# A change to a kernel

A Trainium2 kernel in raw Bass. Each change is traced through the code before it is run; then its result is given, and at the end why.

## The inputs

The reference program's inputs, by name, type and shape:

~~~text
x: float32 [64, 128, 256]
adj: float32 [64, 128, 128]
L0_gnn_Wq: float32 [256, 256]
L0_gnn_bq: float32 [256]
L0_gnn_Wk: float32 [256, 256]
L0_gnn_bk: float32 [256]
L0_gnn_Wv: float32 [256, 256]
L0_gnn_bv: float32 [256]
L0_gnn_Wo: float32 [256, 256]
L0_gnn_bo: float32 [256]
L0_gnn_g1: float32 [256]
L0_gnn_b1: float32 [256]
L0_gnn_g2: float32 [256]
L0_gnn_b2: float32 [256]
L0_gnn_Wf1: float32 [256, 1024]
L0_gnn_bf1: float32 [1024]
L0_gnn_Wf2: float32 [1024, 256]
L0_gnn_bf2: float32 [256]
L1_gnn_W1: float32 [256, 256]
L1_gnn_a_src1: float32 [8, 32]
L1_gnn_a_dst1: float32 [8, 32]
L1_gnn_g1: float32 [256]
L1_gnn_b1: float32 [256]
L1_gnn_W2: float32 [256, 256]
L1_gnn_a_src2: float32 [1, 256]
L1_gnn_a_dst2: float32 [1, 256]
L1_gnn_g2: float32 [256]
L1_gnn_b2: float32 [256]
~~~

## The kernel

This version passes the check below. Parts that the changes do not touch are left out, as marked.

~~~python
from contextlib import ExitStack
import concourse.bass as bass
from concourse import mybir
F32 = mybir.dt.float32
F32R = mybir.dt.float32r
ALU = mybir.AluOpType
ACT = mybir.ActivationFunctionType
AX = mybir.AxisListType.X
P = 128
D = 256
KT = D // P
G = 4
W4 = G * P
H = 8
HD = D // H
HA = HD + 1
FF = 4 * D
FT = FF // P
LOGIT_SCALE = HD ** -0.5
# ... lines 20 to 28 left out
def wait_for(eng, sem, value):
    if isinstance(value, int) and value <= 0:
        return
    eng.wait_ge(sem, value)
def build(nc, x, adj, wq, bq, wk, bk, wv, bv, wo, bo, g1, b1, g2, b2, wf1, bf1, wf2, bf2,
          w1, as1, ad1, lg1, lb1, w2, as2, ad2, lg2, lb2, out):
    NG = x.shape[0]
    NC = NG // G
    assert x.shape[1:] == (P, D) and NC >= 4 and NC % 2 == 0
    ctx = ExitStack()
    with ctx:
        def sb(name, shape, dt=F32):
            return ctx.enter_context(nc.sbuf_tensor(name, shape, dt))
        def sem(name):
            return ctx.enter_context(nc.semaphore(name))
        def psum(name):
            return ctx.enter_context(nc.psum_tensor(name, [P, 512], F32))
# ... lines 46 to 48 left out
        ident = sb("ident", [P, P])
# ... lines 50 to 54 left out
        for name, kt, n in (("wq", KT, D), ("wk", KT, D), ("wv", KT, D), ("wf1", KT, FF),
                            ("wf2", FT, D), ("w1", KT, D), ("w2", KT, D), ("wst1", KT, P), ("wst2", KT, P)):
# ... lines 57 to 73 left out
        half_row = sb("half_row", [P, 2])
# ... lines 75 to 80 left out
        xn = sb("xn", [P, G, D])
        xh = sb("xh", [P, KT, W4], F32R)
        xl = sb("xl", [P, KT, W4], F32R)
        REGION = 58 * 1024
        base_of_region = (nc.sbuf_base + 31) // 32 * 32
        sb("region", [P, REGION // 4 + 8])
        def overlay(base, limit):
            at = [base]
            def alloc(name, shape, dt=F32):
                t = nc.alloc_sbuf_tensor_at(name, shape, dt, offset=at[0])
                n = 4
                for d in shape[1:]:
                    n *= d
                at[0] += (n + 31) // 32 * 32
                assert at[0] <= limit, name
                return t
            return alloc
        o = overlay(base_of_x + NG * D * 2, base_of_x + NG * D * 4)
# ... lines 99 to 102 left out
        o = overlay(base_of_x + 3 * G * D * 4, base_of_x + NG * D * 2)
        scaled = {"wf1": o("wf1_g", [P, KT, FF]), "w1": o("w1_g", [P, KT, D]), "w2": o("w2_g", [P, KT, D])}
        prod = o("prod", [P, KT, D])
        wa = o("wa", [P, 2, 2, KT, H])
        wag = o("wag", [P, 2, 2, KT, H])
# ... lines 108 to 112 left out
        o = overlay(base_of_region, base_of_region + REGION)
        q_sb = [o(f"q{r}", [P, 2, W4]) for r in range(2)]
        k_sb = [o(f"k{r}", [P, 2, W4]) for r in range(2)]
        v_sb = [o(f"v{r}", [P, G * H * HA]) for r in range(2)]
        ft_sb = [o(f"ft{r}", [P, G, P]) for r in range(2)]
        e_sb = o("e_sb", [P, 2 * H, P])
        pt_sb = [o(f"pt_sb{r}", [P, 2 * H, P]) for r in range(2)]
        att = o("att", [P, D])
        att_t = o("att_t", [P, D])
        nmx = o("nmx", [P, 2 * H])
        rsum = o("rsum", [P, H])
        rinv = o("rinv", [P, H])
        b_wide = [o(f"b_wide{n}", [P, KT, P]) for n in range(3)]
        o = overlay(base_of_region, base_of_region + REGION)
        gh = o("gh", [P, FT, W4], F32R)
# ... lines 128 to 144 stand in the diff
        row_e = o("row_e", [P, W4])
        row_c = [o(f"row_c{r}", [P, W4]) for r in range(2)]
        inv = [o(f"inv{r}", [P, W4]) for r in range(2)]
        atc = o("atc", [P, G, D])
        crec = o("crec", [P, G, H])
        xhd = [xh, o("xh2", [P, KT, W4], F32R)]
        xld = [xl, o("xl2", [P, KT, W4], F32R)]
        CA, CB, CC, CD = 0, NC, 2 * NC, 3 * NC
        F = [psum("F0"), psum("F1")]
        BK = ctx.enter_context(nc.psum_tensor("BK", [P, 6, 512], F32))
        LE = BK[:, 0:4, :].rearrange("p r (q n) -> p r q n", n=P)
        O_ps = BK[:, 4, 0:H * HA].rearrange("p (h c) -> p h c", c=HA)
        D_O = (3, 4, 3, 4)
        ROW = {CC: F[1], CD: BK[:, 5, :]}
        def head_out(bank, h):
            return BK[:, bank, h * HA:h * HA + AVW]
        def head_in(t, g, h):
            return t[:, (g * H + h) * HA:(g * H + h) * HA + AVW]
        AT_ps = BK[:, 4, 0:D]
        WO_ps = BK[:, 5, 0:D]
# ... lines 165 to 173 left out
        ln_st, ln_mv, ln_ve, ln_rs, ln_xn, ln_t, ln_xh, ln_xl = (
            sem(n) for n in ("ln_st", "ln_mv", "ln_ve", "ln_rs", "ln_xn", "ln_t", "ln_xh", "ln_xl"))
# ... lines 176 to 187 left out
        c_gt, c_st_done, c_rows, c_rb, c_bqt, c_bq, c_h, c_hb, c_one, c_zero = (
            sem(n) for n in ("c_gt", "c_st_done", "c_rows", "c_rb", "c_bqt", "c_bq", "c_h", "c_hb", "c_one", "c_zero"))
        c_rp, c_lo, c_tms, c_ex = sem("c_rp"), sem("c_lo"), sem("c_tms"), sem("c_ex")
        c_pp, c_o, c_ev, c_rec, c_att, c_x = (sem(n) for n in ("c_pp", "c_o", "c_ev", "c_rec", "c_att", "c_x"))
        r_mn, r_far, r_sh, r_e, r_c, r_t, r_q = (sem(n) for n in ("r_mn", "r_far", "r_sh", "r_e", "r_c", "r_t", "r_q"))
        r_inv = [sem("r_inv0"), sem("r_inv1")]
# ... lines 194 to 196 left out
        EPS = {CA: eps_l0, CB: eps_l0, CC: eps_l1, CD: eps_l1}
        def nm_count(c, first):
            return c if first == CA else c - (CC - NC)
# ... lines 200 to 211 left out
        def hb_view(par, layer):
            if layer == 0:
                return hb[par][:, 0:G * H * HA].rearrange("p (g h c) -> p g h c", g=G, h=H)
# ... lines 215 to 223 left out
        def _(dve):
            def stats(c, i, g):
                dve.bn_stats(st[:, g, :], xs(i, g)).then_inc(ln_st, 1)
            def aggr(c):
                for g in range(G):
                    dve.bn_aggr(mv[:, g, :], st[:, g, :]).then_inc(ln_mv, 1)
            def normalise(c, i, graphs=range(G)):
                dve.wait_ge(ln_rs, c + 1)
                wait_for(dve, ln_t, c * KT)
                for g in graphs:
                    dve.tensor_scalar(xn[:, g, :], xs(i, g), mv[:, g, 0:1], rstd[:, g:g + 1],
                                      ALU.subtract, ALU.mult).then_inc(ln_xn, 1)
            def ln_lo(c):
                for kt in range(KT):
                    dve.wait_ge(ln_xh, c * KT + kt + 1)
                    dve.tensor_tensor(xl[:, kt, :], F[kt][:], xh[:, kt, :].bitcast(F32), ALU.subtract).then_inc(ln_xl, 1)
# ... lines 240 to 245 left out
            def split(name, gain_at):
                hi, lo, w = whl[name][0], whl[name][1], stage[name]
                kts = w.shape[1]
                for kt in range(kts):
                    if gain_at is None:
                        done(dve.tensor_copy(hi[:, kt, :], w[:, kt, :]))
                    else:
                        done(dve.tensor_scalar(hi[:, kt, :], w[:, kt, :], cols[:, gain_at + kt:gain_at + kt + 1], None, ALU.mult))
                settle()
                for kt in range(kts):
                    if gain_at is None:
                        done(dve.tensor_tensor(lo[:, kt, :], w[:, kt, :], hi[:, kt, :].bitcast(F32), ALU.subtract))
                    else:
                        done(dve.scalar_tensor_tensor(out=lo[:, kt, :], in0=w[:, kt, :], scalar=cols[:, gain_at + kt:gain_at + kt + 1],
                                                      in1=hi[:, kt, :].bitcast(F32), op0=ALU.mult, op1=ALU.subtract))
# ... lines 261 to 269 left out
            aggr(0)
# ... lines 271 to 351 left out
            def setup_biases():
                dve.wait_ge(setup_pe, 2)
                done(dve.tensor_tensor(bo_bc[:], BK[:, 3, 0:D], bo_bc[:], ALU.add))
                done(dve.tensor_tensor(bcol[:, 6:14], BK[:, 4, 6:14], cols[:, 14:22], ALU.add))
                done(dve.tensor_scalar(cb[0][:], marks[:, 6:7], FACTOR_SHIFT, None, ALU.mult))
                settle()
                done(dve.scalar_tensor_tensor(out=cb[0][:], in0=BK[:, 4, 14:15], scalar=-0.8, in1=cb[0][:], op0=ALU.mult, op1=ALU.add))
                done(dve.tensor_tensor(cb[1][:], BK[0:ROWS, 4, 15:16], scl[:], ALU.mult))
                done(dve.tensor_copy(c1_bc[:], BK[:, 5, 0:D]))
                done(dve.tensor_copy(c2_bc[:], BK[:, 5, D:2 * D]))
                setup_at["all"] = steps[0]
            def a_ft_out(i, par):
                dve.wait_ge(a_et, i + 1)
                f = ft_sb[par][:].rearrange("p g n -> p (g n)")
                dve.scalar_tensor_tensor(out=f, in0=F[0][:], scalar=1.0 / 3.0, in1=f, op0=ALU.add, op1=ALU.mult).then_inc(a_ft, 1)
            def a_max(sp, half):
                if half == 0:
                    dve.wait_ge(a_l, sp + 1)
                dve.tensor_reduce(nmx[:, half * H:(half + 1) * H].rearrange("p (r q) -> p r q", r=2), LE[:, 2 * half:2 * half + 2],
                                  AX, ALU.max, negate=True).then_inc(a_nm, 1)
            def a_pt_out(sp, par, pp, r):
                dve.wait_ge(a_tt, sp * 4 + (r + 1))
                f = ft_sb[par][:, 2 * pp:2 * pp + 2, :].unsqueeze(2).to_broadcast([P, 2, KT, P])
                dve.tensor_tensor(pt_sb[pp][:, 4 * r:4 * r + 4, :].rearrange("p (g t) n -> p g t n", t=KT),
                                  LE[:, r].rearrange("p (g t) n -> p g t n", t=KT), f, ALU.mult).then_inc(a_pt, 1)
            def a_norm(s):
# ... lines 378 to 383 left out
                dve.tensor_tensor(att[:].rearrange("p (h d) -> p h d", d=HD), O_ps[:, :, 0:HD],
                                  rinv[:].unsqueeze(2).to_broadcast([P, H, HD]), ALU.mult).then_inc(a_att, 1)
# ... lines 386 to 389 left out
            def a_stats(i, half, par, graphs):
                final = isinstance(i, int) and i == NC - 1
# ... lines 392 to 400 left out
            def a_step(i, half, par):
                first, tail = (isinstance(i, int) and i == n for n in (0, NC))
                for pp in range(2):
                    s, sp = i * G + (2 * pp - G), i * 2 + (pp - 2)
                    back = not (isinstance(s, int) and s < 2)
                    old = not (isinstance(s, int) and s < 3)
# ... lines 407 to 436 left out
                    if pp == 0 and not tail:
                        aggr(i + CA + 1)
# ... lines 439 to 447 left out
            def b_step(i, half, par):
                final = isinstance(i, int) and i == NC - 1
                nxt = 0 if final else i + 1
                for f in range(FT):
# ... lines 452 to 454 left out
                    dve.tensor_tensor(gl[:, f, :], gf[f % 2][:], gh[:, f, :].bitcast(F32), ALU.subtract).then_inc(b_gl, 1)
# ... lines 456 to 460 left out
                    if f == 2:
                        aggr(i + CB + 1)
# ... lines 463 to 465 left out
                for g in range(G):
                    dve.wait_ge(b_o, i * G + g + 1)
                    dve.wait_ge(b_xb, i * G + g + 1)
                    dve.tensor_tensor(xs(i, g), BK[:, 4 + g % 2, 0:D], xs(i, g), ALU.add).then_inc(b_x, 1)
            chunks(dve, b_step)
            def rows_max(i):
                dve.wait_ge(c_st_done, i + NC + 1)
                dve.tensor_reduce(tmx[:], ROW[CD][TROW:TROW + 24, :].rearrange("p (g n) -> p g n", n=P), AX, ALU.max).then_inc(c_rows, 1)
            def rows_cap(i):
                dve.wait_ge(c_ex, i + 1)
                dve.tensor_scalar(rb[0:ROWS, :], rb[0:ROWS, :], ROW_LIMIT, None, ALU.min).then_inc(c_rb, 1)
            def row_minima(i):
                dve.wait_ge(c_st_done, i + 1)
                dve.tensor_reduce(row_mn[:], ROW[CC][:].rearrange("p (g n) -> p g n", n=P), AX, ALU.min).then_inc(r_mn, 1)
            def row_shifts(i):
                dve.wait_ge(r_far, i + 1)
                dve.wait_ge(r_mn, i + 1)
                dve.scalar_tensor_tensor(out=row_sh[:], in0=row_mn[:], scalar=own_row[:, 0:1], in1=far_mx[:],
                                         op0=ALU.mult, op1=ALU.add).then_inc(r_sh, 1)
            def row_limits(i, par):
# ... lines 486 to 499 stand in the diff
                                  ALU.mult).then_inc(c_hb, 1)
            def far_stats(i):
                c = i + CC + 2
                wraps = isinstance(i, int) and i >= NC - 2
                nxt = i + 2 - NC if wraps else i + 2
                dve.wait_ge(ln_mv, c * G)
                if wraps:
                    dve.wait_ge(c_x, C_START + (nxt + 1) * G)
                for g in range(G):
                    stats(c, nxt, g)
# ... lines 510 to 521 stand in the diff
                wait_for(dve, c_att, i * G + C_START)
# ... lines 523 to 571 stand in the diff
                wait_for(dve, d_o, i * G)
                for g in range(G):
                    if g == G - 1:
                        wait_for(dve, ln_st, stats_done)
                    dve.scalar_tensor_tensor(out=pp[0][:, g, :], in0=BK[:, 0, g * P:(g + 1) * P],
                                             scalar=bq_sb[par][:, g, 16:17], in1=gts(i, g),
                                             op0=ALU.max, op1=ALU.mult).then_inc(d_pp, 1)
            def d_recip(i, g):
                dve.wait_ge(d_o, i * G + g + 1)
                dve.reciprocal(crec[:, g, 0:1], BK[:, D_O[g], D:D + 1]).then_inc(d_rec, 1)
            def d_norm(i, half, par, g):
# ... lines 583 to 586 left out
                dve.scalar_tensor_tensor(out=y_sb[par][:, g, :], in0=BK[:, D_O[g], 0:D], scalar=crec[:, g, 0:1],
                                         in1=xs(i, g), op0=ALU.mult, op1=ALU.add).then_inc(d_y, 1)
            def d_lo(i, par):
                for kt in range(KT):
                    dve.wait_ge(ln_xh, (i + CD) * KT + kt + 1)
                    dve.tensor_tensor(xld[par][:, kt, :], F[kt][:], xhd[par][:, kt, :].bitcast(F32), ALU.subtract).then_inc(ln_xl, 1)
            def c2_step(i, half, par):
                back = not (isinstance(i, int) and i == 0)
                more, ahead, far = (not (isinstance(i, int) and i >= NC - n) for n in (1, 2, 3))
                prev = (i - 1, half - (1 - par), 1 - par)
                if ahead:
                    dve.wait_ge(ln_nm, nm_count(i + CD + 1, CD))
                if back:
                    d_scale(i - 1, 1 - par, (i + CD + 3) * G if ahead else 0)
                elif ahead:
                    dve.wait_ge(ln_st, (i + CD + 3) * G)
                if ahead:
                    aggr(i + CD + 2)
# ... lines 605 to 607 left out
                if far:
                    dve.wait_ge(ln_mv, (i + CD + 3) * G)
                    stats(i + CD + 3, i + 3, 0)
# ... lines 611 to 613 left out
                if far:
                    stats(i + CD + 3, i + 3, 1)
# ... lines 616 to 620 left out
                if far:
                    stats(i + CD + 3, i + 3, 2)
                if back:
                    d_norm(*prev, 2)
                if more:
                    d_lo(i + 1, 1 - par)
                if back:
                    d_recip(i - 1, 3)
                if far:
# ... lines 630 to 635 stand in the diff
                stats(CD + 2, 2, g)
            chunks(dve, c2_step, tail=4)
            d_scale(NC - 1, 1)
            for g in range(G):
                d_recip(NC - 1, g)
                d_norm(NC - 1, NC // 2 - 1, 1, g)
        @block.sync
        def _(sp):
            def gate(sem, value):
                if isinstance(value, int) and value <= 0:
# ... lines 646 to 654 left out
            def load_a(i, half, par):
# ... lines 656 to 660 left out
                if isinstance(i, int) and i == 0:
# ... lines 662 to 666 left out
            def a_step(i, half, par):
                if not (isinstance(i, int) and i == NC - 1):
                    load_a(i + 1, half + par, 1 - par)
                if isinstance(i, int) and i == 1:
# ... lines 671 to 682 left out
            def c1_step(i, half, par):
                if not (isinstance(i, int) and i == NC - 1):
                    load_c(i + 1, 1 - par, CC)
            def c2_step(i, half, par):
                if not (isinstance(i, int) and i == 0):
                    gate(d_y, i * G)
                    sp.dma_start(out[bass.ds(i * G - G, G)].rearrange("g p d -> p g d"), y_sb[1 - par][:]).then_inc(y_out[1 - par], 16)
            load_c(0, 0, CC)
# ... lines 691 to 697 left out
        def _(pool):
            pool.sem_inc(c_att, C_START)
            pool.sem_inc(c_x, C_START)
            pool.memset(ident[:], 0.0).then_inc(s_ident, 1)
# ... lines 702 to 706 left out
            pool.affine_select(out=ident[:], in_=ident[:], compare_op=ALU.not_equal, fill=1.0, base=0,
# ... lines 708 to 714 left out
            def setup_gains():
                pool.wait_ge(w_in[2], 32)
                pool.wait_ge(w_in[1], 32)
                for name, gain_at in FF_L1:
                    if gain_at is not None:
                        w = stage[name]
                        pool.tensor_tensor(scaled[name][:], w[:],
                                           cols[:, gain_at:gain_at + KT].unsqueeze(2).to_broadcast([P, KT, w.shape[2]]),
                                           ALU.mult).then_inc(setup_pool, 1)
            def setup_lo():
                pool.wait_ge(setup_pool, 3)
                for n, (name, gain_at) in enumerate(FF_L1):
                    hi, lo = whl[name]
                    pool.wait_ge(setup_act, n + 1)
                    pool.tensor_tensor(lo[:], (stage if gain_at is None else scaled)[name][:],
                                       hi[:].bitcast(F32), ALU.subtract).then_inc(setup_pool, 1)
# ... lines 731 to 735 left out
            def neg_mean_of(c, first):
                pool.wait_ge(ln_rs, c + 1)
                pool.tensor_tensor(ve[:], mv[:, :, 0], rstd[:], ALU.mult).then_inc(ln_mr, 1)
                pool.wait_ge(ln_mr, nm_count(c, first))
                pool.tensor_tensor(neg_mr[:], zero_g[:], ve[:], ALU.subtract).then_inc(ln_nm, 1)
# ... lines 741 to 744 left out
            for first, last in ((CA, NC - 1), (CB, NC - 1), (CC, NC - 1), (CD, NC - 1)):
                def norms(i, half, par, first=first):
                    final = isinstance(i, int) and i == NC - 1
                    if first == CC:
                        add_bias(i, CC, c1_bc, c_xb)
                        if not (isinstance(i, int) and i < 2):
# ... lines 751 to 753 left out
                    if first == CA and not (isinstance(i, int) and i == 0):
                        add_bias(i, CA, bo_bc, a_xb)
                    if first == CD:
                        add_bias(i, CD, c2_bc, d_xb)
                        if not (isinstance(i, int) and i >= NC - 2):
                            pool.wait_ge(ln_xn, (i + CD + 2) * G)
                            rstd_of(i + CD + 2, EPS[CD])
                            neg_mean_of(i + CD + 2, CD)
                    elif first == CC:
                        pool.wait_ge(ln_xn, (i + CC + 2) * G)
                        rstd_of(i + CC + 2, EPS[CC])
                        neg_mean_of(i + CC + 2, CC)
# ... lines 766 to 780 left out
                def rows_lo(e, par):
                    pool.wait_ge(c_rp, e + 1)
                    pool.tensor_tensor(rp[par][32:40, :], rb[32:40, :], rp[par][32:40, :].bitcast(F32), ALU.subtract).then_inc(c_lo, 1)
                    pool.wait_ge(c_lo, e + 1)
                def residual_share(i, par):
                    for g in range(G):
                        pool.wait_ge(c_rec, i + 1)
                        wait_for(pool, c_x, i * G + C_START)
                        pool.tensor_tensor(atc[:, g, :].rearrange("p (h d) -> p h d", d=HD),
                                           o_sb[par][:, g, :].rearrange("p (h c) -> p h c", c=HA)[:, :, 0:HD],
                                           crec[:, g, :].unsqueeze(2).to_broadcast([P, H, HD]), ALU.mult).then_inc(c_att, 1)
# ... lines 792 to 796 left out
                if first == CC:
                    pool.wait_ge(ln_xn, (CC + 1) * G)
                    rstd_of(CC + 1, EPS[CC])
                    neg_mean_of(CC + 1, CC)
                chunks(pool, norms)
                if first == CC:
# ... lines 803 to 807 left out
        def _(act):
            for vec, at in small_cols:
                n = vec.shape[0] // P
                with nc.allow_non_contiguous_dma("a vector as columns"):
                    act.dma_start(cols[:, at:at + n], vec.rearrange("(k p) -> p k", p=P)).then_inc(w_in[3], 16)
# ... lines 813 to 816 left out
            def setup_hi():
                act.wait_ge(setup_pool, 3)
                act.wait_ge(w_in[1], 32)
                for name, gain_at in FF_L1:
                    act.activation(whl[name][0][:], (stage if gain_at is None else scaled)[name][:], ACT.Copy).then_inc(setup_act, 1)
            def ln_hi(c):
                for kt in range(KT):
                    act.wait_ge(ln_t, c * KT + kt + 1)
                    act.activation(xh[:, kt, :], F[kt][:], ACT.Copy).then_inc(ln_xh, 1)
            def a_adj(i, par):
                act.wait_ge(adj_t, i + 1)
                act.activation(ft_sb[par][:].rearrange("p g n -> p (g n)"), F[0][:], ACT.Exp,
                               bias=exp_bias[:, 0:1], scale=2.0).then_inc(a_et, 1)
            def a_qk_out(i, par, n):
                dst = (q_sb, k_sb)[n // 2][par][:, n % 2, :]
                act.wait_ge(a_qk, i * 4 + n + 1)
                act.activation(dst, F[(n + 1) % 2][:], ACT.Identity, bias=bcol[:, n:n + 1],
                               scale=LOGIT_SCALE if n < 2 else 1.0).then_inc(a_qkev, 1)
            def a_v_out(i, par, n):
                act.wait_ge(a_v, i * 2 + n + 1)
                for e in range(2):
                    r = act.activation(v_sb[par][:, (2 * n + e) * H * HA:(2 * n + e + 1) * H * HA].rearrange("p (h c) -> p h c", c=HA)[:, :, 0:HD],
                                       F[1 - n][:, e * D:(e + 1) * D].rearrange("p (h c) -> p h c", c=HD), ACT.Copy)
                r.then_inc(a_vev, 1)
            def a_exps(sp, r):
                if r % 2 == 0:
                    act.wait_ge(a_nm, sp * 2 + (r // 2 + 1))
                for q in range(4):
                    j = 4 * r + q
                    e = act.activation(e_sb[:, j, :], LE[:, r, q, :], ACT.Exp, bias=nmx[:, j:j + 1], scale=1.0)
                e.then_inc(a_e, 1)
            def a_att_copy(s):
                act.wait_ge(a_at, s + 1)
                wait_for(act, a_wo, s)
                act.activation(att_t[:], AT_ps, ACT.Copy).then_inc(a_ac, 1)
            def normalise(i, first, graphs):
                if isinstance(i, int) and i == NC - 1:
                    if first == CD:
# ... lines 855 to 861 left out
                for g in graphs:
                    act.activation(xn[:, g, :], xs(nxt, g), ACT.Identity, scale=rstd[:, g:g + 1],
                                   bias=neg_mr[:, g:g + 1]).then_inc(ln_xn, 1)
            def a_step(i, half, par):
                first, tail = (isinstance(i, int) and i == n for n in (0, NC))
                for pp in range(2):
                    s, sp = i * G + (2 * pp - G), i * 2 + (pp - 2)
                    back = not (isinstance(s, int) and s < 2)
# ... lines 870 to 913 left out
            def b_step(i, half, par):
                for f in range(FT):
# ... lines 916 to 919 left out
                    act.activation(gf[f % 2][:], BK[:, f % 4, :], ACT.Gelu, bias=bcol[:, 6 + f:7 + f])
                    act.activation(gh[:, f, :], BK[:, f % 4, :], ACT.Gelu, bias=bcol[:, 6 + f:7 + f]).then_inc(b_gh, 1)
                ln_hi(i + CB + 1)
            act.activation(warm[:], zero_g[:], ACT.Gelu)
            act.wait_ge(a_x, NG)
            chunks(act, b_step)
# ... lines 926 to 949 stand in the diff
                for to, of in ((0, 64), (64, 0)):
                    r = act.activation(far_mx[to:to + 64, :], row_mn[of:of + 64, :], ACT.Identity, bias=cb[0][of:of + 64, 0:1],
                                       scale=far_row[of:of + 64, 0:1])
                r.then_inc(r_far, 1)
            def row_exps(i):
                act.wait_ge(r_sh, i + 1)
                wait_for(act, r_c, i)
                for g in range(G):
# ... lines 958 to 969 stand in the diff
                normalise(i, CD, range(G))
                rows_shift(i)
                wait_for(act, c_lo, i)
                rows_exp(i)
                if not (isinstance(i, int) and i == NC - 1):
                    d_hi(i + 1, 1 - par)
                wait_for(act, d_bc, i - 1)
                act.wait_ge(c_rb, i + 1)
                act.activation(rp[par][0:ROWS, :], rb[0:ROWS, :], ACT.Copy).then_inc(c_rp, 1)
                bq_out(i, par, 1)
            def d_hi(i, par):
                for kt in range(KT):
                    act.wait_ge(ln_t, (i + CD) * KT + kt + 1)
                    act.activation(xhd[par][:, kt, :], F[kt][:], ACT.Copy).then_inc(ln_xh, 1)
            def rows_shift(i):
                act.wait_ge(c_rows, i + 1)
                act.activation(tms[0:24, :], tmx[:], ACT.Identity, bias=cb[1][0:24, 0:1], scale=msc[0:24, 0:1])
                act.activation(tms[32:40, :], tmx[0:8, :], ACT.Identity, bias=cb[1][0:8, 0:1],
                               scale=msc[0:8, 0:1]).then_inc(c_tms, 1)
            def rows_exp(i):
                act.wait_ge(c_tms, i + 1)
                for g in range(G):
                    r = act.activation(rb[0:ROWS, g * P:(g + 1) * P], ROW[CD][0:ROWS, g * P:(g + 1) * P], ACT.Exp, bias=tms[:, g:g + 1], scale=1.0)
                r.then_inc(c_ex, 1)
            def bq_out(i, par, layer):
                heads = (H, 1)[layer]
# ... lines 996 to 1001 stand in the diff
                act.activation(hb_view(par, layer)[:, :, :, D // heads], row[:, :, 8:8 + heads], ACT.Copy).then_inc(c_one, 1)
            def d_hb(i, par, n):
                e = i + NC
                act.wait_ge(c_bq, e + 1)
                act.wait_ge(c_h, e * 2 + 1 + n)
                for g in range(2 * n, 2 * n + 2):
                    r = act.activation(hb[par][:, g * (D + 1):g * (D + 1) + D],
# ... lines 1009 to 1015 stand in the diff
                    wait_for(act, c_att, (i - 1) * G + C_START)
                act.wait_ge(c_o, i * H + first + heads)
                act.activation(o_sb[par][:, :, first * HA:(first + heads) * HA],
# ... lines 1019 to 1027 stand in the diff
            chunks(act, c2_step)
            d_hb(NC - 1, 1, 1)
        @block.tensor
        def _(pe):
            def three(dst, w_hi, w_lo, m_hi, m_lo, start, stop):
                pe.matmul(dst, w_hi, m_hi, start=start, stop=False)
                pe.matmul(dst, w_hi, m_lo, start=False, stop=False)
                return pe.matmul(dst, w_lo, m_hi, start=False, stop=stop)
            def wide(dst, name, at):
                hi, lo = whl[name]
                for kt in range(KT):
                    r = three(dst, hi[:, kt, at:at + P], lo[:, kt, at:at + P], xh[:, kt, :], xl[:, kt, :], kt == 0, kt == KT - 1)
                return r
            def tall(dst, name, g, start, par=0):
                hi, lo = whl[name]
                for kt in range(KT):
                    n = slice(g * P, (g + 1) * P)
                    pe.matmul(dst, xhd[par][:, kt, n], hi[:, kt, :], start=start and kt == 0, stop=False, skip_group_check=True)
# ... lines 1046 to 1056 stand in the diff
                    r = pe.matmul(BK[0:rows, 4, col:col + 1], w[:, kt, m:m + width], cols[:, b_at + kt:b_at + kt + 1],
                                  start=(kt == 0), stop=(kt == KT - 1), skip_group_check=True)
                return r
            pe.wait_ge(w_in[3], 16 * len(small_cols))
            pe.wait_ge(w_in[0], 64)
            for n, name in enumerate(("wq", "wk", "wv")):
# ... lines 1063 to 1065 left out
            def setup_biases():
# ... lines 1067 to 1070 left out
                pe.wait_ge(setup_dve, setup_at["rows"])
                for layer, b_at in ((0, 22), (1, 26)):
                    bias_column(wc[:, layer], 0, P, b_at, P, 14 + layer)
                for n, (dst, name) in enumerate(((BK[:, 3, 0:D], "wo"), (BK[:, 5, 0:D], "w1"), (BK[:, 5, D:2 * D], "w2"))):
# ... lines 1075 to 1079 left out
            def a_proj(i, n):
                wait_for(pe, *(((ln_xl, (i + CA) * KT + 2)), (a_ft, i + 1), (a_qkev, i * 4 + 1), (a_qkev, i * 4 + 2))[n])
                wide(F[(n + 1) % 2][:], ("wq", "wk")[n // 2], (n % 2) * P).then_inc(a_qk, 1)
            def a_vproj(i, g):
                n, e = g // 2, g % 2
                pe.wait_ge(a_qkev, i * 4 + 3 + n)
                r = tall(F[1 - n][:, e * D:(e + 1) * D], "wv", g, e == 0)
                if e == 1:
                    r.then_inc(a_v, 1)
            def adj_turn(c, half, par, first):
                before = {CA: 0, CC: NC // 2}[first]
                pe.wait_ge(adj_ld[par], (half + 1 + before) * 16)
                pe.wait_ge(ln_xl, c * KT + 1)
                for g in range(G):
                    r = pe.transpose(F[0][:, g * P:(g + 1) * P], adj_in[par][:, g, :], ident[:])
                r.then_inc(adj_t, 1)
            def a_logits(sp, i, par, pp):
                pe.wait_ge(a_qkev, i * 4 + 4)
                wait_for(pe, a_pt, sp * 4)
                for g in range(2):
                    n = slice((2 * pp + g) * P, (2 * pp + g + 1) * P)
                    for t in range(KT):
                        for r in range(4):
                            rows = slice(r * HD, (r + 1) * HD)
                            m = pe.matmul(LE[:, r, 2 * g + t, :], q_sb[par][rows, t, n], k_sb[par][rows, t, n],
                                          start=True, stop=True, tile_position=(r * HD, 0))
                m.then_inc(a_l, 1)
            def a_turn(sp, r):
                pe.wait_ge(a_e, sp * 4 + (r + 1))
                for q in range(4):
                    m = pe.transpose(LE[:, r, q, :], e_sb[:, 4 * r + q, :], ident[:])
                m.then_inc(a_tt, 1)
            def a_av(s, sp, i, par, pp, g):
# ... lines 1113 to 1115 left out
                for h in range(H):
                    j, at = 4 * (h % 4) + 2 * g + h // 4, ((2 * pp + g) * H + h) * HA
                    for c in range(4):
                        rows = slice(c * HD, (c + 1) * HD)
                        m = pe.matmul(O_ps[rows, h, :], pt_sb[pp][:, j, rows], v_sb[par][:, at:at + HA],
                                      start=True, stop=True, tile_position=(0, c * HD))
                m.then_inc(a_o, 1)
            def a_attn_turn(s):
                pe.wait_ge(a_att, s + 1)
                for kt in range(KT):
                    m = pe.transpose(AT_ps[:, kt * P:(kt + 1) * P], att[:, kt * P:(kt + 1) * P], ident[:])
# ... lines 1127 to 1133 left out
            def a_step(i, half, par):
                first, tail = (isinstance(i, int) and i == n for n in (0, NC))
                for pp in range(2):
                    s, sp = i * G + (2 * pp - G), i * 2 + (pp - 2)
                    back = not (isinstance(s, int) and s < 2)
                    old = not (isinstance(s, int) and s < 3)
                    before = (i - 2, par, 1) if pp == 0 else (i - 1, 1 - par, 0)
                    if isinstance(i, int) and i == 1 and pp == 0:
# ... lines 1142 to 1144 left out
                    if pp == 0:
                        wait_for(pe, a_vev, i * 2)
                        ln_turn(i + CA)
# ... lines 1148 to 1199 left out
            def b_step(i, half, par):
                pe.wait_ge(ln_xl, (i + CB) * KT + 2)
                for f in range(FT):
                    wait_for(pe, b_gh, i * FT + (f - 3))
                    wide(BK[:, f % 4, :], "wf1", f * P).then_inc(b_h, 1)
                ln_turn(i + CB + 1)
                hi, lo = whl["wf2"]
                for g in range(G):
                    dst = BK[:, 4 + g % 2, 0:D]
# ... lines 1209 to 1212 left out
                        pe.matmul(dst, gh[:, f, n], hi[:, f, :], start=(f == 0), stop=False)
                        pe.matmul(dst, gl[:, f, n], hi[:, f, :], start=False, stop=False)
                        r = pe.matmul(dst, gh[:, f, n], lo[:, f, :], start=False, stop=(f == FT - 1))
                    r.then_inc(b_o, 1)
            pe.wait_ge(a_x, NG)
            pe.wait_ge(setup_act, setup_act_steps)
# ... lines 1219 to 1226 stand in the diff
            def c_st(i, first, kt, par=0):
                pe.wait_ge(ln_xl, (i + first) * KT + 2)
                hi, lo = whl[("wst1", "wst2")[(first - CC) // NC]]
                r = three(ROW[first][:], hi[:, kt, :], lo[:, kt, :], xhd[par][:, kt, :], xld[par][:, kt, :], kt == 0, kt == KT - 1)
                if kt == KT - 1:
                    r.then_inc(c_st_done, 1)
            def row_turn(i, par):
                pe.wait_ge(r_c, i + 1)
                for g in range(G):
                    r = pe.transpose(ROW[CC][:, g * P:(g + 1) * P], row_c[par][:, g * P:(g + 1) * P], ident[:])
                r.then_inc(r_t, 1)
            def c_b_turn(i):
                pe.wait_ge(c_rb, i + 1)
                for g in range(G):
                    r = pe.transpose(ROW[CD][:, g * P:(g + 1) * P], rb[:, g * P:(g + 1) * P], ident[:])
                r.then_inc(c_bqt, 1)
            def ratios(i, par, t):
                pe.wait_ge(r_inv[t], i + 1)
                wait_for(pe, c_pp, i * H + 4 * t)
                for g in range(G):
                    n = slice(g * P, (g + 1) * P)
                    for r in range(4):
                        rows = slice(r * 32, r * 32 + 4)
                        m = pe.matmul(BK[:, r, n], inv[t][rows, n], row_c[par][rows, n], start=True, stop=True, tile_position=(r * 32, 0))
                m.then_inc(r_q, 1)
            def c_av(i, par, h):
                k = h // 3
                first, heads = HEAD_GROUPS[k]
                pe.wait_ge(c_pp, i * H + h + 1)
                if h == 0:
                    pe.wait_ge(c_hb, i * 2 + 2)
                    pe.wait_ge(c_one, i + 1)
                if h == first:
                    wait_for(pe, c_ev, i * len(HEAD_GROUPS) + (k - 1))
                for g in range(G):
# ... lines 1262 to 1268 stand in the diff
            def c_h_out(g, par):
                r = tall(F[g // 2][:, (g % 2) * D:(g % 2 + 1) * D], "w1", g, g % 2 == 0, par)
                if g % 2 == 1:
# ... lines 1272 to 1309 stand in the diff
                wait_for(pe, d_pp, i * G)
                pe.matmul(BK[:, 0, :], sel[:], rp[par][:], start=True, stop=True).then_inc(d_bc, 1)
            def d_av(i, par, g):
                if g == 0:
                    pe.wait_ge(c_hb, (i + NC) * 2 + 2)
                    pe.wait_ge(c_one, i + NC + 1)
                pe.wait_ge(d_pp, i * G + g + 1)
                wait_for(pe, d_y, i * G + (g - 1))
                pe.matmul(BK[:, D_O[g], 0:D + 1], pp[0][:, g, :], hb[par][:, g * (D + 1):(g + 1) * (D + 1)],
                          start=True, stop=True).then_inc(d_o, 1)
            def d_h(i, par, g):
                r = tall(BK[:, 1 + g // 2, (g % 2) * D:(g % 2 + 1) * D], "w2", g, g % 2 == 0, par)
                if g % 2 == 1:
                    r.then_inc(c_h, 1)
            def c2_step(i, half, par):
                back = not (isinstance(i, int) and i == 0)
# ... lines 1326 to 1328 left out
                for kt in range(KT):
                    c_st(i, CD, kt, par)
                wait_for(pe, c_hb, (i + NC) * 2)
# ... lines 1332 to 1336 left out
                if not (isinstance(i, int) and i == NC - 1):
# ... lines 1338 to 1346 left out
            d_bcast(NC - 1, last)
            for g in range(G):
                d_av(NC - 1, last, g)
# ... lines 1350 to 1368 left out
~~~

## The check

Each version is built for the chip and then run in the instruction-level simulator with its race detector on. The run must end, and the outputs must be finite and agree with the reference within bounds. A version can fail by a data race, a semaphore race, a deadlock, NaN or inf, wrong values, a read of memory that it has not written, or a refusal by the build. The simulator fills memory that was never written with NaN and refuses most reads of bytes that still belong to an earlier tile.

## Change 1, to the kernel above

~~~diff
--- before.py
+++ after.py
@@ -128,17 +128,19 @@
         gl = o("gl", [P, FT, W4], F32R)
         gf = [o(f"gf{r}", [P, W4]) for r in range(2)]
         gt_all = overlay(at_wf1, at_wf1 + 4 * KT * FF * 4)("gt_all", [P, NG * P])
-        o = overlay(base_of_region, base_of_region + 2 * 4 * G * H * HA)
+        base_of_pp = base_of_region + 2 * 4 * G * H * HA
+        o = overlay(base_of_region, base_of_pp)
         y_sb = [o(f"y{r}", [P, G, D]) for r in range(2)]
+        o = overlay(base_of_pp + 5 * 4 * W4, base_of_pp + H * 4 * W4)
+        rb = o("rb", [P, W4])
+        rp = [o(f"rp{r}", [P, W4], F32R) for r in range(2)]
         o = overlay(base_of_region, base_of_region + REGION)
         o_sb = [o(f"o_sb{r}", [P, G, H * HA]) for r in range(2)]
+        pp = [o(f"pp{r}", [P, G, P]) for r in range(H)]
         hb = [o(f"hb{r}", [P, G * H * HA + AVW - HA]) for r in range(2)]
         bq_sb = [o(f"bqs{r}", [P, G, 24]) for r in range(2)]
-        rp = [o(f"rp{r}", [P, W4], F32R) for r in range(2)]
         tmx = o("tmx", [24, G])
         tms = o("tms", [ROWS, G])
-        rb = o("rb", [P, W4])
-        pp = [o(f"pp{r}", [P, G, P]) for r in range(4)]
         far_mx = o("far_mx", [P, G])
         row_mn = o("row_mn", [P, G])
         row_sh = o("row_sh", [P, G])
@@ -486,14 +488,9 @@
                 dve.wait_ge(r_e, i + 1)
                 wait_for(dve, r_q, i * 2 - 2)
                 dve.tensor_scalar(row_c[par][:], row_e[:], row_cap[:, 0:1], None, ALU.min).then_inc(r_c, 1)
-            def inverse_rows(i, par):
-                dve.wait_ge(r_c, i + 1)
-                wait_for(dve, r_q, i * 2 - 1)
-                for to, of in ((0, 64), (64, 0)):
-                    r = dve.tensor_scalar(inv[0][to:to + 64, :], row_c[par][of:of + 64, :], half_row[of:of + 64, 0:1], None, ALU.mult)
-                r.then_inc(r_inv[0], 1)
             def hb_out(e, par, n):
                 dve.wait_ge(c_h, e * 2 + n + 1)
+                wait_for(dve, c_o, (e - 1) * H)
                 dve.tensor_tensor(hb_view(par, 0)[:, 2 * n:2 * n + 2, :, 0:HD],
                                   F[n][:].rearrange("p (g h d) -> p g h d", g=2, h=H),
                                   bq_sb[par][:, 2 * n:2 * n + 2, 8:8 + H].unsqueeze(3).to_broadcast([P, 2, H, HD]),
@@ -510,12 +507,12 @@
             def lo_part(i, par):
                 for kt in range(KT):
                     dve.wait_ge(ln_xh, (i + CC) * KT + kt + 1)
-                    dve.tensor_tensor(xld[par][:, kt, :], F[kt][:], xhd[par][:, kt, :].bitcast(F32), ALU.subtract).then_inc(ln_xl, 1)
+                    dve.tensor_tensor(xld[par][:, kt, :], BK[:, kt, :], xhd[par][:, kt, :].bitcast(F32), ALU.subtract).then_inc(ln_xl, 1)
             def c_scale(i, h):
                 dve.wait_ge(r_q, i * 2 + h // 4 + 1)
                 dve.wait_ge(c_gt, i + 1)
-                wait_for(dve, c_o, i * H + (h - 3))
-                dve.scalar_tensor_tensor(out=pp[h % 4][:].rearrange("p g n -> p (g n)"), in0=BK[:, h % 4, :], scalar=1.0,
+                wait_for(dve, c_o, (i - 1) * H + (h + 1))
+                dve.scalar_tensor_tensor(out=pp[h][:].rearrange("p g n -> p (g n)"), in0=BK[:, h % 4, :], scalar=1.0,
                                          in1=gt_all[:, bass.ds(i * W4, W4)], op0=ALU.max, op1=ALU.mult).then_inc(c_pp, 1)
             def c_recip(i, par):
                 dve.wait_ge(c_ev, i * len(HEAD_GROUPS) + len(HEAD_GROUPS))
@@ -523,49 +520,49 @@
                 dve.reciprocal(crec[:], o_sb[par][:].rearrange("p g (h c) -> p g h c", c=HA)[:, :, :, HD]).then_inc(c_rec, 1)
             def c1_step(i, half, par):
                 back = not (isinstance(i, int) and i == 0)
+                if back:
+                    dve.wait_ge(c_bq, i)
+                    hb_out(i - 1, 1 - par, 1)
+                    c_scale(i - 1, 0)
+                    c_scale(i - 1, 1)
                 row_minima(i)
                 if back:
-                    c_scale(i - 1, 0)
+                    c_scale(i - 1, 2)
+                    c_scale(i - 1, 3)
                 row_shifts(i)
                 if back and not (isinstance(i, int) and i == 1):
                     c_recip(i - 2, par)
-                if back:
-                    for h in range(1, 4):
-                        c_scale(i - 1, h)
-                row_limits(i, par)
-                inverse_rows(i, par)
                 far_stats(i)
                 dve.wait_ge(ln_st, (i + CC + 3) * G)
                 dve.wait_ge(ln_nm, nm_count(i + CC + 1, CC))
+                if back:
+                    c_scale(i - 1, 4)
+                aggr(i + CC + 2)
+                row_limits(i, par)
+                if back:
+                    for h in range(5, H):
+                        c_scale(i - 1, h)
+                lo_part(i + 1, 1 - par)
                 dve.wait_ge(c_bq, i + 1)
                 hb_out(i, par, 0)
-                if back:
-                    c_scale(i - 1, 4)
-                    c_scale(i - 1, 5)
-                hb_out(i, par, 1)
-                aggr(i + CC + 2)
-                if back:
-                    c_scale(i - 1, 6)
-                    c_scale(i - 1, 7)
-                lo_part(i + 1, 1 - par)
             dve.wait_ge(b_x, NG)
             dve.memset(tms[:], 0.0).then_inc(c_zero, 1)
-            dve.memset(rb[:], 0.0).then_inc(c_zero, 1)
             for r in range(2):
                 dve.memset(hb[r][:, G * H * HA:], 0.0).then_inc(c_zero, 1)
-                dve.memset(rp[r][:].bitcast(F32), 0.0).then_inc(c_zero, 1)
-            dve.wait_ge(c_zero, 6)
             dve.wait_ge(ln_mv, (CC + 1) * G)
             for g in range(G):
                 stats(CC + 1, 1, g)
             dve.wait_ge(ln_st, (CC + 2) * G)
             aggr(CC + 1)
             chunks(dve, c1_step)
-            for h in range(H):
+            last = (NC - 1) % 2
+            hb_out(NC - 1, last, 1)
+            for h in range(4):
                 c_scale(NC - 1, h)
-                if h == 0:
-                    c_recip(NC - 2, NC % 2)
-            c_recip(NC - 1, (NC - 1) % 2)
+            c_recip(NC - 2, 1 - last)
+            for h in range(4, H):
+                c_scale(NC - 1, h)
+            c_recip(NC - 1, last)
             def d_scale(i, par, stats_done=0):
                 dve.wait_ge(c_bq, i + NC + 1)
                 dve.wait_ge(d_bc, i + 1)
@@ -630,6 +627,10 @@
                     stats(i + CD + 3, i + 3, 3)
                 if back:
                     d_norm(*prev, 3)
+            dve.wait_ge(c_o, NC * H)
+            dve.memset(rb[:], 0.0).then_inc(c_zero, 1)
+            for r in range(2):
+                dve.memset(rp[r][:].bitcast(F32), 0.0).then_inc(c_zero, 1)
             dve.wait_ge(c_x, C_START + 3 * G)
             dve.wait_ge(ln_mv, (CD + 2) * G)
             for g in range(G):
@@ -926,24 +927,24 @@
             act.activation(warm[:], zero_g[:], ACT.Exp)
             def c1_step(i, half, par):
                 back = not (isinstance(i, int) and i == 0)
-                if back and not (isinstance(i, int) and i == 1):
-                    c_out_copy(i - 2, par, 2)
                 normalise(i, CC, range(G))
                 far_minima(i)
+                if back and not (isinstance(i, int) and i == 1):
+                    c_out_copy(i - 2, par, 1)
+                    c_out_copy(i - 2, par, 2)
                 act.wait_ge(adj_t, i + NC + 1)
                 act.activation(gt_all[:, bass.ds(i * W4, W4)], F[0][:], ACT.Exp).then_inc(c_gt, 1)
                 row_exps(i)
+                hi_part(i + 1, 1 - par)
                 bq_out(i, par, 0)
+                inverse_rows(i, par, 0)
                 if back:
                     c_out_copy(i - 1, 1 - par, 0)
-                inverse_rows(i, par)
-                hi_part(i + 1, 1 - par)
-                if back:
-                    c_out_copy(i - 1, 1 - par, 1)
+                inverse_rows(i, par, 1)
             def hi_part(i, par):
                 for kt in range(KT):
                     act.wait_ge(ln_t, (i + CC) * KT + kt + 1)
-                    act.activation(xhd[par][:, kt, :], F[kt][:], ACT.Copy).then_inc(ln_xh, 1)
+                    act.activation(xhd[par][:, kt, :], BK[:, kt, :], ACT.Copy).then_inc(ln_xh, 1)
             def far_minima(i):
                 act.wait_ge(r_mn, i + 1)
                 wait_for(act, r_sh, i)
@@ -958,12 +959,12 @@
                     r = act.activation(row_e[:, g * P:(g + 1) * P], ROW[CC][:, g * P:(g + 1) * P], ACT.Exp, bias=row_sh[:, g:g + 1],
                                        scale=row_sign[:, 0:1])
                 r.then_inc(r_e, 1)
-            def inverse_rows(i, par):
+            def inverse_rows(i, par, t):
                 act.wait_ge(r_c, i + 1)
-                wait_for(act, r_q, i * 2)
+                wait_for(act, r_q, i * 2 - 1 + t)
                 for to, of in ((0, 64), (64, 0)):
-                    r = act.activation(inv[1][to:to + 64, :], row_c[par][of:of + 64, :], ACT.Copy, scale=half_row[of:of + 64, 1:2])
-                r.then_inc(r_inv[1], 1)
+                    r = act.activation(inv[t][to:to + 64, :], row_c[par][of:of + 64, :], ACT.Copy, scale=half_row[of:of + 64, t:t + 1])
+                r.then_inc(r_inv[t], 1)
             def c2_front(i, par):
                 if not (isinstance(i, int) and i == 0):
                     d_hb(i - 1, 1 - par, 1)
@@ -996,6 +997,7 @@
                 act.wait_ge(*((r_t, i + 1) if layer == 0 else (c_bqt, i + 1)))
                 row = ROW[(CC, CD)[layer]][:].rearrange("p (g c) -> p g c", c=P)
                 if layer == 0:
+                    wait_for(act, c_o, (i - 1) * H)
                     act.activation(bq_sb[par][:, :, 8:16], row[:, :, 8:16], ACT.Copy).then_inc(c_bq, 1)
                 else:
                     act.activation(bq_sb[par][:], row[:, :, 0:24], ACT.Copy).then_inc(c_bq, 1)
@@ -1009,7 +1011,7 @@
                                        BK[:, 1 + n, (g % 2) * D:(g % 2 + 1) * D],
                                        ACT.Copy, scale=bq_sb[par][:, g, 8:9])
                 r.then_inc(c_hb, 1)
-            act.wait_ge(c_zero, 6)
+            act.wait_ge(c_zero, 3)
             def c_out_copy(i, par, k):
                 first, heads = HEAD_GROUPS[k]
                 if k == 0:
@@ -1019,9 +1021,11 @@
                                BK[:, 4 + (par + k) % 2, 0:G * heads * HA].rearrange("p (g c) -> p g c", g=G), ACT.Copy).then_inc(c_ev, 1)
             chunks(act, c1_step)
             last = (NC - 1) % 2
+            c_out_copy(NC - 2, 1 - last, 1)
             c_out_copy(NC - 2, 1 - last, 2)
             for k in range(len(HEAD_GROUPS)):
                 c_out_copy(NC - 1, last, k)
+            act.wait_ge(c_zero, 6)
             def c2_step(i, half, par):
                 c2_front(i, par)
                 d_hb(i, par, 0)
@@ -1046,11 +1050,11 @@
                     pe.matmul(dst, xld[par][:, kt, n], hi[:, kt, :], start=False, stop=False, skip_group_check=True)
                     r = pe.matmul(dst, xhd[par][:, kt, n], lo[:, kt, :], start=False, stop=(kt == KT - 1), skip_group_check=True)
                 return r
-            def ln_turn(c):
+            def ln_turn(c, banks=F):
                 pe.wait_ge(ln_xn, c * G + G)
                 for kt in range(KT):
                     for g in range(G):
-                        r = pe.transpose(F[kt][:, g * P:(g + 1) * P], xn[:, g, kt * P:(kt + 1) * P], ident[:])
+                        r = pe.transpose(banks[kt][:, g * P:(g + 1) * P], xn[:, g, kt * P:(kt + 1) * P], ident[:])
                     r.then_inc(ln_t, 1)
             def bias_column(w, m, width, b_at, rows, col):
                 for kt in range(KT):
@@ -1219,8 +1223,8 @@
             pe.wait_ge(setup_pool, setup_pool_steps)
             chunks(pe, b_step)
             def c1_turn(i):
-                pe.wait_ge(c_hb, i * 2)
-                ln_turn(i + CC)
+                wait_for(pe, c_pp, (i - 2) * H + 6)
+                ln_turn(i + CC, [BK[:, kt, :] for kt in range(KT)])
             def c2_turn(i):
                 pe.wait_ge(ln_xl, (i + CD) * KT)
                 ln_turn(i + CD)
@@ -1262,7 +1266,7 @@
                     at = (g * heads + h - first) * HA
                     for c in range(4):
                         rows = slice(c * HD, (c + 1) * HD)
-                        r = pe.matmul(BK[rows, 4 + (par + k) % 2, at:at + HA], pp[h % 4][:, g, rows],
+                        r = pe.matmul(BK[rows, 4 + (par + k) % 2, at:at + HA], pp[h][:, g, rows],
                                       hb[par][:, (g * H + h) * HA:(g * H + h + 1) * HA],
                                       start=True, stop=True, tile_position=(0, c * HD))
                 r.then_inc(c_o, 1)
@@ -1272,38 +1276,40 @@
                     r.then_inc(c_h, 1)
             def c1_step(i, half, par):
                 back = not (isinstance(i, int) and i == 0)
+                far = back and not (isinstance(i, int) and i == 1)
+                if back:
+                    pe.wait_ge(ln_xl, (i + CC) * KT + 2)
+                    ratios(i - 1, 1 - par, 0)
+                    pe.wait_ge(c_hb, i * 2)
                 c_st(i, CC, 0, par)
                 c_st(i, CC, 1, par)
-                if back:
-                    ratios(i - 1, 1 - par, 0)
+                if far:
+                    for h in range(4, H):
+                        c_av(i - 2, par, h)
                 adj_turn(i + CC, half, par, CC)
                 if back:
-                    c_av(i - 1, 1 - par, 0)
-                    c_av(i - 1, 1 - par, 1)
+                    ratios(i - 1, 1 - par, 1)
                 pe.wait_ge(c_gt, i + 1)
                 c_h_out(0, par)
                 c_h_out(1, par)
+                c1_turn(i + 1)
                 row_turn(i, par)
                 if back:
-                    c_av(i - 1, 1 - par, 2)
-                    c_av(i - 1, 1 - par, 3)
-                    ratios(i - 1, 1 - par, 1)
+                    for h in range(4):
+                        c_av(i - 1, 1 - par, h)
                 pe.wait_ge(c_one, i + 1)
                 c_h_out(2, par)
                 c_h_out(3, par)
-                if back:
-                    c_av(i - 1, 1 - par, 4)
-                c1_turn(i + 1)
-                if back:
-                    for h in range(5, H):
-                        c_av(i - 1, 1 - par, h)
             pe.wait_ge(b_x, NG)
             chunks(pe, c1_step)
             last = (NC - 1) % 2
-            for t in range(2):
-                ratios(NC - 1, last, t)
-                for h in range(4 * t, 4 * t + 4):
-                    c_av(NC - 1, last, h)
+            pe.wait_ge(ln_xl, (CD + 1) * KT)
+            ratios(NC - 1, last, 0)
+            for h in range(4, H):
+                c_av(NC - 2, 1 - last, h)
+            ratios(NC - 1, last, 1)
+            for h in range(H):
+                c_av(NC - 1, last, h)
             def d_bcast(i, par):
                 pe.wait_ge(c_rp, i + 1)
                 pe.wait_ge(c_lo, i + 1)
~~~

### Trace

1. Hunks in order.
- Layout: `pp` goes from 4 to 8 tiles. `rb` and `rp` move onto the bytes of `pp[5..7]`.
- DVE: `inverse_rows` goes; `hb_out` gains a `c_o` wait; `lo_part` reads `BK` banks 0 and 1; `c_scale` writes `pp[h]` under a new `c_o` count; `c1_step` and its tail are reordered; the `rb`/`rp` memsets move to just before phase D.
- ACT: `c1_step` is reordered; `hi_part` reads `BK`; `inverse_rows` serves both `t`; `bq_out` waits on `c_o`; the `c_zero` wait splits into 3 and 6.
- PE: `ln_turn` takes `banks`; `c1_turn` waits on `c_pp`; `c_av` reads `pp[h]`; the step and tail are reordered.

2. Space in the region, in bytes: `o_sb` 8448, `pp` 16384 (24832), `hb` 8448 plus padding (33280), `bq_sb` 768 (34048), five small tiles 160 (34208), `row_e` 2048, `row_c` 4096, `inv` 4096, `atc` 4096, `crec` 128, `xh2` and `xl2` 8192: 56864 of 59392. `AVW` is not printed; `head_out`, as defined, takes slices up to 7*33+AVW, which likely stay inside a 512-element bank row. That would bound AVW by 281, so padding is likely at most 2*992 = 1984, giving 58848. It fits. The second overlay holds three 2048-byte tiles in exactly 3*2048.

3. Do `rb` and `rp` collide with live `pp[5..7]`? DVE runs `dve.wait_ge(c_o, NC * H)` before the memsets, so every `c_av` read is finished, and `c_av` itself waited for the `c_pp` writes. Phase D uses only `pp[0]`. ACT writes `rb` after `act.wait_ge(c_zero, 6)`; PE reads `rp` after `c_rp`, which ACT raises later still. The zeroed rows above `ROWS` are thus written before the transposes read them. The early wait of 3 matches `tms` and two `hb` pads; the next increment is on the same engine behind the `c_o` wait.

4. `y_sb` still ends at 8192, inside the 8448 of `o_sb`. New phase C offsets lie over phase B's `gh`/`gl`/`gf`; DVE and PE both wait `b_x` NG, which follows every `b_o`, and ACT's first region writes follow `r_mn` or later increments.

5. PE trip i, for i≥2: ratios(i-1,0); `c_hb` 2i; c_st into F[1]; c_av(i-2,4..7); adj_turn into F[0]; ratios(i-1,1); c_h_out 0,1 into F[0]; c1_turn(i+1) into BK0,1; row_turn into F[1]; c_av(i-1,0..3); c_h_out 2,3 into F[1].
Could the turn overwrite ratios? With argument i+1, `wait_for(pe, c_pp, (i - 2) * H + 6)` is (i-1)*8+6, so heads 0 to 5 of chunk i-1 have been scaled, including head 4 from BK0 and 5 from BK1. Heads 6 and 7 use BK2 and BK3. Trip 0 gives -2 (no wait), after `b_x` freed the banks; trip 1 gives 6.

6. Could the next ratios overwrite the turned values? `pe.wait_ge(ln_xl, (i + CC) * KT + 2)` demands both `lo_part` reads, and these follow ACT's `ln_xh`. The tail asks `(CD + 1) * KT`, the same count for chunk NC. `lo_part` waits `ln_xh` per bank, so ACT and DVE do not read the same bank together.

7. F banks: the old `c1_turn` waited `c_hb`; that wait is gone. `pe.wait_ge(c_hb, i * 2)` now stands before c_st, so hb_out(i-1,1) has read F[1]. Adj_turn(0) and c_st(0) wait `ln_xl` for the F copies of the last phase B turn. At the phase D boundary, `c2_turn(1)` waits `ln_xl` and, in `ln_turn`, `ln_xn`, and hb_out(NC-1,1) now comes after `lo_part(NC)`. This looked exposed. However, the PE tail's c_av(NC-1,0) executes `pe.wait_ge(c_hb, i * 2 + 2)`, which is 2*NC, before that turn. It is covered.

8. `pp[h]` reuse: is `c_o` still counted in head order? Trip i issues (i-2,4..7) then (i-1,0..3), and the tail finishes (NC-2,4..7) then NC-1. The page on TensorE states that matmuls complete in program order. So `(i - 1) * H + (h + 1)` really names c_av(i-1,h), the last reader.

9. `hb[par]` is last read by chunk e-2; `wait_for(dve, c_o, (e - 1) * H)` needs chunks 0 to e-2 done. The same count guards ACT's `bq_sb` and ones column. For i=2 it is 8, reached by c_av(0,7) in PE trip 2, before row_turn(2).

10. BK4/5: c_av waits `c_ev >= 3c + k - 1`. ACT copies (i-2,1), (i-2,2), (i-1,0) in a trip: groups remain in order. For i=2, c_av(0,6) needs 1, given in ACT trip 1; c_av(1,0) needs 2 and c_av(1,3) needs 3, given earlier in ACT trip 2. Phase D's entry to BK5 depends on PE lines among 1338 to 1346, which are left out.

11. `inv[t]`: `wait_for(act, r_q, i * 2 - 1 + t)` gives 2i-1 for t=0 and 2i for t=1, exactly ratios(i-1,t). `row_c[par]` is rewritten only after `r_q` 2i-2, the end of ratios(i-2). Only ACT now raises `r_inv`. Column 0 of `half_row` is a new ACT read; its writer is in left-out lines, and column 1 was already read there. PSUM and SBUF operands are legal for both engines.

12. `xhd[1-par]` is rewritten by hi_part(i+1), after `ln_t`, which PE issues behind chunk i-1's c_st and c_h_out. Chunk NC lands in `xhd[0]`, as `c2_step` at 0 expects. `crec` keeps its `c_att` wait, and `aggr` still follows the `ln_st` and `ln_nm` waits.

13. Deadlock in a middle trip? DVE starts with hb_out(i-1,1), which releases c_st. Heads 0,1 need ratios(i-1,0), fed by ACT's earlier `inverse_rows`. `row_minima` releases `far_minima`, then `row_shifts`; `c_recip(i-2)` needs c_av(i-2,7), which PE runs without a new DVE result. Head 4 needs ratios(i-1,1), behind adj_turn only. `row_limits` needs `row_exps`, behind `c_gt`. Head 5 releases c1_turn, then hi_part, `lo_part`, row_turn, `bq_out` and hb_out(i,0). No wait points back.

14. Tail: DVE's hb_out(NC-1,1) precedes heads 0..3; PE runs c_av(NC-2,4..7) before ratios t=1; ACT copies (NC-2,1), (NC-2,2) with no dependence on later heads; `c_recip(NC-2)` then heads 4..7. `act.wait_ge(c_zero, 6)` is after all copies that the memset's `c_o` needs. The chain ends.

15. Weighing: no fault was found in the printed lines. The riskiest new access is the transpose into BK0 and BK1 beside the ratios, closed by the `c_pp` count of (i-1)*8+6 and the `ln_xl` wait ahead of the next ratios. What remains is the left-out waits at the phase D boundary. The forecast is a pass.

Verdict before the run: it passes the check (chance of passing: 83 in 100).

### Result

The version passed the check. It also gave the right result on a Trainium2 chip.

## Why change 1 passed

A near version read memory that it had not written, or went out of bounds:

~~~text
RuntimeError: Attempt to read data for sbuf tensor rp0_98 (id: 110) accessed memory that's potentially conflicting with
  - pp6_108 (line 90, 
~~~

From that version to this one:

~~~diff
--- before.py
+++ after.py
@@ -629,6 +629,7 @@
                     d_norm(*prev, 3)
             dve.wait_ge(c_o, NC * H)
-            for n in range(5, H):
-                dve.memset(pp[n][:], 0.0).then_inc(c_zero, 1)
+            dve.memset(rb[:], 0.0).then_inc(c_zero, 1)
+            for r in range(2):
+                dve.memset(rp[r][:].bitcast(F32), 0.0).then_inc(c_zero, 1)
             dve.wait_ge(c_x, C_START + 3 * G)
             dve.wait_ge(ln_mv, (CD + 2) * G)
~~~

The place that could most easily break is the new overlay. `rb`, `rp[0]` and `rp[1]` start at `base_of_pp + 5*4*W4`, so at 2048 bytes each they lie exactly on `pp[5]`, `pp[6]` and `pp[7]`.

ACT later writes only `rp[par][0:ROWS, :]`, while `pe.matmul(BK[:, 0, :], sel[:], rp[par][:], ...)` reads all P rows. The remaining rows must therefore have been written through `rp` after the last use of `pp`. The `rp` loop does that, and `dve.memset(rb[:], 0.0)` does the same for `rb`, whose P rows `c_b_turn` transposes. They stand behind `dve.wait_ge(c_o, NC * H)`, and `act.wait_ge(c_zero, 6)` holds back ACT's writes (3 early increments plus 3).

The near version had the same wait and the same three increments, but zeroed the bytes as `pp[n]`. Its message names `rp0` against `pp6`, which is the pair the offsets predict. The bytes held zeros but still belonged to `pp`. The reading instruction is not named; it is likely that matmul.

The deciding rule is the simulator's ownership of bytes by tile, shown by the message. The near version on a chip: not run.

The trace in hindsight. Step 3 decided it: it puts `rb`/`rp` on `pp[5..7]`, closes the old reads by `c_o` and the new rows by the memsets. It did not say that the zeroing of `rp` must go through the new names, which is what the near version broke. Step 15 ranked the BK0/BK1 turn higher.

Step 13 has two false phrases. "behind adj_turn only": `ratios` also waits `r_inv[1]` and `c_pp` at (i-1)*8+4, hence heads 0 to 3. "without a new DVE result": PE first passes `pe.wait_ge(c_hb, i * 2)`, fed by this trip's `hb_out(i - 1, 1 - par, 1)`. Heads 0 to 3 and that `hb_out` stand earlier on DVE, and ACT raises `r_inv[1]` at the end of its previous trip, so no cycle follows.

Step 2's padding bound is inferred from `head_out`; steps 10 and 11 left BK5's entry and `half_row` to unseen lines. The pass settles these in the simulator.

To carry over. When a tile is moved onto bytes of an older tile and later read beyond the rows its producer fills, check that the rest is written through the new tile's name, after the older tile's last read and before the first new read.
